# A change to a kernel

A Trainium2 kernel in raw Bass for eight cores. Each change is traced through the code before it is run; then its result is given, and at the end why.

## The inputs

The reference program's inputs, by name, type and shape, before any split over the cores:

~~~text
L0_attn_x: float32 [16, 1024, 256]
L0_attn_W_ret: float32 [256, 256]
L0_attn_b_ret: float32 [256]
L0_attn_ln1_scale: float32 [256]
L0_attn_ln1_bias: float32 [256]
L0_attn_W1: float32 [256, 1024]
L0_attn_b1: float32 [1024]
L0_attn_W2: float32 [1024, 256]
L0_attn_b2: float32 [256]
L0_attn_ln2_scale: float32 [256]
L0_attn_ln2_bias: float32 [256]
L0_ffn_W_fc: float32 [1024, 256]
L0_ffn_ln_w: float32 [1024]
L0_ffn_ln_b: float32 [1024]
L0_ffn_W_proj: float32 [256, 1024]
~~~

## The kernel

This version passes the check below. Parts that the changes do not touch are left out, as marked.

~~~python
from contextlib import ExitStack
import concourse.bass as bass
from concourse import mybir
F32 = mybir.dt.float32
F16 = mybir.dt.float16
U32 = mybir.dt.uint32
ALU = mybir.AluOpType
ACT = mybir.ActivationFunctionType
AX_X = mybir.AxisListType.X
P = 128
H = 256
F = 1024
KC = H // P
FC = F // P
TILES = 4
TOK = TILES * P
HALF = 512
NG = 4
# ... lines 19 to 25 stand in the diff
EPS = 1e-5
COLUMNS, _next = {}, 0
for _name, _width in (("b_ret", KC), ("s1", KC), ("bias1", KC), ("b1", FC), ("ln_w", FC), ("ln_b", FC)):
    COLUMNS[_name] = (_next, _next + _width)
    _next += _width
N_COLUMNS = _next
ROWS = ("s1", "bias1", "b2", "s2", "bias2")
S_RET, S_W1, S_W1_RAW, S_B1, S_BIAS1, S_W2, S_LNW, S_LNB = range(8)
S_GELU = S_W1_RAW
X0T_AT, GATES_AT, STAT1_AT, RET_AT, X2T_AT = 1, 3, 2, 5, 6
VARIANCE_AT, STATX_AT = 4, 2
XHAT_AT = 2
X0T0_AT, GATES0_AT, STATX0_AT = 3, 4, 7
# ... lines 39 to 45 stand in the diff
CENTRE_AT, OUT_AT = 2, {2: (4, 6), 3: (4, None)}
PARTS_AT = 5
def preln_retention_ffn_ternary_kernel(nc, x, W_ret, W1, W2, W_fcT, W_projT, columns, b_rows, out):
    B, S, _ = x.shape
    BLOCKS = B * S // TOK
    assert S == 2 * TOK and BLOCKS == 4
    LAST = BLOCKS - 1
    X1_BY_VECTOR = (0,)
    TAIL = range(1, BLOCKS)
    x_flat = x.rearrange("b s d -> (b s) d")
    out_flat = out.rearrange("b s d -> (b s) d")
    with ExitStack() as ctx:
        def sb(name, shape, dt=F32):
            return ctx.enter_context(nc.sbuf_tensor(name, shape, dt))
        def sem(name):
            return ctx.enter_context(nc.semaphore(name))
        wret_hi, wret_lo = sb("wret_hi", [P, KC, H], F16), sb("wret_lo", [P, KC, H], F16)
        w1_hi, w1_lo = sb("w1_hi", [P, KC, F], F16), sb("w1_lo", [P, KC, F], F16)
        w2_hi, w2_lo = sb("w2_hi", [P, FC, H], F16), sb("w2_lo", [P, FC, H], F16)
        qfc = sb("qfc", [P, KC, F], F16)
        qproj = sb("qproj", [P, FC, H], F16)
        wret_raw, w1_raw = sb("wret_raw", [P, KC, H]), sb("w1_raw", [P, KC, F])
        wfc_raw, wproj_raw = sb("wfc_raw", [P, KC, F]), sb("wproj_raw", [P, FC, H])
# ... lines 69 to 72 left out
        def column(name):
            return cols[:, slice(*COLUMNS[name])]
# ... lines 75 to 80 left out
        abs_sum = sb("abs_sum", [P, 2])
# ... lines 82 to 84 left out
        sq_sum, sq_all = sb("sq_sum", [P, 8]), sb("sq_all", [P, 8])
# ... lines 86 to 90 left out
        x_in, x_bias = sb("x_in", [P, 2, TILES, H]), sb("x_bias", [P, 2, TILES, H])
        x0, hs, xhat = sb("x0", [P, TILES, H]), sb("hs", [P, TILES, H]), sb("xhat", [P, TILES, H])
# ... lines 93 to 99 left out
        xhT_hi, xhT_lo = sb("xhT_hi", [P, KC, TOK], F16), sb("xhT_lo", [P, KC, TOK], F16)
# ... lines 101 to 113 left out
        parts = wret_raw[:].rearrange("p c n -> p (c n)").bitcast(F16).rearrange("p (c m) -> p c m", m=P)
# ... lines 115 to 124 left out
        acc = [ctx.enter_context(nc.psum_tensor(f"acc{j}", [P, 2, H], F32)) for j in range(2)]
        ring = [ctx.enter_context(nc.psum_tensor(f"ring{j}", [P, HALF], F32)) for j in range(NG)]
        front = [ctx.enter_context(nc.psum_tensor(f"front{j}", [P, HALF], F32)) for j in range(2)]
        b1_sums, w2_sums, abs_sums_all = acc[1][:, 0, 0:FC], acc[1][:, 0, FC:FC + 3], acc[0][:, 0, 0:2]
        loaded = {n: sem(f"loaded_{n}") for n in ("W_ret", "W1", "W2", "W_fc", "W_proj", "cols", "rows")}
        constants = sem("constants")
        sums_ret, sums_w1, sums_w2, sums_abs = (sem(n) for n in ("sums_ret", "sums_w1", "sums_w2", "sums_abs"))
        squares_w1 = sem("squares_w1")
        totals_ret, totals_w1, totals_w2, totals_abs = (
            sem(n) for n in ("totals_ret", "totals_w1", "totals_w2", "totals_abs"))
        dve_setup = sem("dve_setup")
        ret_scaled, w1_scaled, w2_scaled = sem("ret_scaled"), sem("w1_scaled"), sem("w2_scaled")
# ... lines 137 to 152 left out
        x0_ready, xbias_ready = sem("x0_ready"), sem("xbias_ready")
        x0_transposed, x0_hi, x0_lo = sem("x0_transposed"), sem("x0_hi"), sem("x0_lo")
        gates_ready, tanh_ready, scan_ready = sem("gates_ready"), sem("tanh_ready"), sem("scan_ready")
        ret_back, hs_ready = sem("ret_back"), sem("hs_ready")
        xhat_first = sem("xhat_first")
        xhat_ready, hmul_done, hres_ready = sem("xhat_ready"), sem("hmul_done"), sem("hres_ready")
        xh_transposed, xh_hi, xh_lo = sem("xh_transposed"), sem("xh_hi"), sem("xh_lo")
        up1, gelu1, g1_hi, g1_lo = sem("up1"), sem("gelu1"), sem("g1_hi"), sem("g1_lo")
        down1, z_ready = sem("down1"), sem("z_ready")
        zn_done, zmul_done, z_shifted, x1_ready = (sem(n) for n in ("zn_done", "zmul_done", "z_shifted", "x1_ready"))
        x2_ready, x1b_ready, gback_ready = sem("x2_ready"), sem("x1b_ready"), sem("gback_ready")
        x2_transposed, x2_hi, x2_lo = sem("x2_transposed"), sem("x2_hi"), sem("x2_lo")
        up2, gelu2 = sem("up2"), sem("gelu2")
        g2_hi, g2_lo, squared = sem("g2_hi"), sem("g2_lo"), sem("squared")
        g_started, g_added, sq_added = sem("g_started"), sem("g_added"), sem("sq_added")
        g_totals, sq_totals, g_means, g_diff = (
            sem(n) for n in ("g_totals", "sq_totals", "g_means", "g_diff"))
        down2, centred, y_ready = sem("down2"), sem("centred"), sem("y_ready")
        moved = sem("moved")
        x0_first = sem("x0_first")
# ... lines 173 to 180 stand in the diff
            return {1: STAT1_FIRST_AT, LAST: STAT1_LATE_AT}.get(k, STAT1_AT)
        def store_tiles(b):
            return 1 if b == LAST else 2
        def x2t_at(k):
            return X2T_FIRST_AT if k == 1 else X2T_AT
        def statx_at(k):
            return {0: STATX0_AT, 1: STATX1_AT}.get(k, STATX_AT)
        def early(k):
            return EARLY if k in (1, LAST) else 0
        def runs(b):
            return 0 <= b < BLOCKS
        def loads_of(b):
            return 16 * (b // 2) if b % 2 == 0 else 16 * (b // 2 + 1)
        @block.sync
        def _(sp):
            def tokens(flat, b, first=0, tiles=TILES):
                return flat[b * TOK + first * P:b * TOK + (first + tiles) * P, :].rearrange("(t p) d -> p t d", p=P)
            def load(b):
                sp.dma_start(x_in[:, b % 2], tokens(x_flat, b)).then_inc(x_loaded[b % 2], 16)
            def weight(dst, src, name):
# ... lines 201 to 207 stand in the diff
            weight(wfc_raw[:], W_fcT, "W_fc")
            sp.dma_start(rows[:].rearrange("p n d -> p (n d)"), b_rows.partition_broadcast(P))\
                .then_inc(loaded["rows"], 16)
            weight(wproj_raw[:], W_projT, "W_proj")
            for k in range(-1, BLOCKS + 2):
                if runs(k + 3) and runs(k + 1):
                    sp.wait_ge(xbias_ready, nth(k + 1, 1, 1))
                    load(k + 3)
                if runs(k - 2):
                    b = k - 2
                    step = store_tiles(b)
                    for t in range(0, TILES, step):
                        sp.wait_ge(y_ready, nth(b, TILES, t + step))
                        sp.dma_start(tokens(out_flat, b, t, step), y[:, b % 2, t:t + step])\
# ... lines 222 to 225 left out
        def _(pool):
# ... lines 227 to 230 left out
            pool.affine_select(out=ident[:], in_=ident[:], compare_op=ALU.not_equal, fill=1.0,
                               base=0, pattern=[[-1, P]], channel_multiplier=1).then_inc(constants, 1)
            pool.memset(expo[:], -0.5).then_inc(constants, 1)
            pool.memset(halves[:], 0.5).then_inc(constants, 1)
            pool.wait_ge(constants, 6)
            def inverse_root(n, b):
                pool.wait_ge(st_ready[n], nth(b, 1, 1))
                pool.tensor_tensor(rstd[n][:], var_eps[n][:], expo[:], ALU.pow).then_inc(rs_done[n], 1)
                pool.wait_ge(rs_done[n], nth(b, 1, 1))
            def normalise(dst, src, n, done, first=0):
                for t in range(first, TILES):
                    last = pool.tensor_scalar(dst[:, t], src[:, t], neg_mean[n][:, t:t + 1],
                                              rstd[n][:, t:t + 1], ALU.add, ALU.mult)
                last.then_inc(done, 1)
# ... lines 245 to 253 stand in the diff
                    .then_inc(w1_lo_rest, 1)
            def gate_roots(b):
                inverse_root("g", b)
                pool.tensor_scalar(g_back[:], rstd["g"][:], gate_back[:, 0:1], None, ALU.mult)\
                    .then_inc(gback_ready, 1)
            def add_bias(b):
                pool.tensor_tensor(x_bias[:, b % 2], x_in[:, b % 2], over_tiles(bias2_row), ALU.add)\
                    .then_inc(xbias_ready, 1)
            def add_square(b, c):
                pool.wait_ge(squared, nth(b, FC, c + 1))
                if c > 1:
                    pool.wait_ge(sq_added, nth(b, FC - 1, c - 1))
                total = g_sum[b % 2][:, 1]
# ... lines 267 to 272 stand in the diff
                pool.tensor_tensor(h_res[:, b % 2], xhat[:], over_tiles(s1_row), ALU.mult).then_inc(hmul_done, 1)
                pool.wait_ge(hmul_done, nth(b, 1, 1))
                pool.tensor_tensor(h_res[:, b % 2], h_res[:, b % 2], over_tiles(hbias_row), ALU.add)\
                    .then_inc(hres_ready, 1)
            def x2_out(b):
                inverse_root("1", b)
                normalise(x2, x1_of[b], "1", x2_ready)
            def add_row(b):
                pool.wait_ge(x2_ready, nth(b, 1, 1))
                if b == 0:
                    pool.wait_ge(ternary_rows_ready, 2)
                pool.tensor_tensor(x1_of[b], x1_of[b], over_tiles(bp_row), ALU.add).then_inc(x1b_ready, 1)
            def zero_and_picks():
                pool.wait_ge(wret_lo_done, 1)
# ... lines 287 to 292 left out
            def z_normalised(k):
                inverse_root("z", k)
                normalise(x1_of[k], z, "z", zn_done)
# ... lines 296 to 301 left out
            def hidden_normalised(b):
                inverse_root("h", b)
                normalise(xhat, hs, "h", xhat_ready)
            def next_x(b):
                inverse_root("x", b)
                normalise(x0, x_in[:, b % 2], "x", x0_ready)
# ... lines 308 to 311 left out
            def first_layers():
# ... lines 313 to 315 left out
                inverse_root("z", 0)
# ... lines 317 to 336 left out
            def second_layers():
# ... lines 338 to 342 left out
                    if c == 4:
                        z_to_x1(LAST)
                for c in range(1, FC):
                    add_square(2, c)
                    if c == 2:
                        gate_roots(1)
                    if c == 3:
                        x2_out(LAST)
                for c in range(1, FC):
                    add_square(LAST, c)
                    if c == 1:
                        gate_roots(2)
                    if c == 3:
                        add_row(LAST)
# ... lines 357 to 370 stand in the diff
            pool.wait_ge(xhat_first, 1)
            residual(0)
            first_layers()
# ... lines 374 to 379 stand in the diff
            def high_parts(b, dst, transposed, done):
                for m in range(KC):
                    act.wait_ge(transposed, nth(b, KC, m + 1))
                    act.activation(dst[:, m], front[m][:], ACT.Copy).then_inc(done, 1)
            def gates_tanh(b):
                for m in range(KC):
                    act.wait_ge(gates_ready, nth(b, KC, m + 1))
                    act.activation(tanh[:, m], front[m][:], ACT.Tanh, bias=bret_half[:, m:m + 1],
                                   scale=ret_scale[:, 0:1]).then_inc(tanh_ready, 1)
            def abs_sums(n):
                act.wait_ge(loaded[("W_fc", "W_proj")[n]], 16)
                act.activation(scratch[n], (wfc_raw, wproj_raw)[n][:].rearrange("p c d -> p (c d)"), ACT.Abs,
                               accum_out=abs_sum[:, n:n + 1]).then_inc(sums_abs, 1)
            def below(n):
# ... lines 394 to 399 left out
            def w2_high(half):
                cut = slice(half * FC // 2, (half + 1) * FC // 2)
                act.activation(w2_hi[:, cut], w2_raw[:, cut], ACT.Copy, scale=part_inv[:, S_W2:S_W2 + 1])\
                    .then_inc(w2_hi_done, 1)
            def gelu_second(b, c):
                g = ring[c % NG]
                act.wait_ge(up2, nth(b, FC, c + 1))
                act.activation(g[:], g[:], ACT.Gelu, scale=1.0 / NORM_SCALE).then_inc(gelu2, 1)
            def squares(b, c):
# ... lines 409 to 417 left out
                act.activation(dst, ring[c % NG][:], ACT.Square).then_inc(squared, 1)
            def start_sum(b):
                if b >= 2:
                    act.wait_ge(g_totals, nth(b - 2, 1, 1))
                act.activation(g_sum[b % 2][:, 0], ring[0][:], ACT.Copy).then_inc(g_started, 1)
# ... lines 423 to 428 left out
                                   acc[j][:].rearrange("p t d -> p (t d)"), ACT.Copy).then_inc(moved, 1)
            def gelu_and_high(k, c):
                g = ring[c % NG]
                act.wait_ge(up1, nth(k, FC, c + 1))
                act.activation(g[:], g[:], ACT.Gelu_apprx_tanh, bias=b1_full[:, c:c + 1],
                               scale=w1_scale[:, 0:1]).then_inc(gelu1, 1)
                act.wait_ge(gelu1, nth(k, FC, c + 1))
                act.activation(g1T_hi[:, c], g[:], ACT.Copy, scale=part_inv[:, S_GELU:S_GELU + 1])\
                    .then_inc(g1_hi, 1)
            def step(k):
                for c in range(FC):
                    if runs(k):
                        gelu_and_high(k, c)
                    if k == 0 and c == 0:
# ... lines 443 to 449 stand in the diff
                    if c == x2t_at(k) and k in (1, 2):
                        high_parts(k - 1, x2T[(k - 1) % 2][0], x2_transposed, x2_hi)
                for c in range(FC):
                    if k == 1:
                        second(k - 1, c)
                    if c == (XHAT_AT if k == 1 else 0) and runs(k + 1):
                        high_parts(k + 1, xhT_hi, xh_transposed, xh_hi)
            def second(b, c):
                gelu_second(b, c)
                act.wait_ge(gelu2, nth(b, FC, c + 1))
                act.activation(g2T_hi[:, c], ring[c % NG][:], ACT.Copy, scale=gate_col[:, c:c + 1])\
                    .then_inc(g2_hi, 1)
                squares(b, c)
                if c == 0:
                    start_sum(b)
            def second_layers():
                for b in TAIL:
                    for c in range(FC):
                        second(b, c)
                        if c == 0 and b > 1:
                            product_out(b - 1)
                        if c == X2T_SECOND_AT.get(b):
                            high_parts(b + 1, x2T[(b + 1) % 2][0], x2_transposed, x2_hi)
            act.wait_ge(loaded["W_ret"], 16)
            act.activation(square[:, 0], wret_raw[:].rearrange("p c n -> p (c n)"), ACT.Square,
                           accum_out=sq_sum[:, S_RET:S_RET + 1]).then_inc(sums_ret, 1)
            act.wait_ge(ret_scaled, 1)
# ... lines 477 to 488 stand in the diff
            act.wait_ge(w1_scaled, 2)
# ... lines 490 to 498 stand in the diff
            for k in range(BLOCKS):
                step(k)
            second_layers()
        @block.vector
        def _(dve):
            count = [0]
            def go(instruction):
                count[0] += 1
                instruction.then_inc(dve_setup, 1)
            def settle():
                dve.wait_ge(dve_setup, count[0])
            def link(instruction):
                go(instruction)
                settle()
            def small_columns():
                dve.wait_ge(loaded["cols"], 16)
                for n, name in enumerate(("b1", "bias1", "ln_w", "ln_b")):
                    go(dve.tensor_reduce(out=small[:, n:n + 1], in_=column(name), axis=AX_X, op=ALU.max,
                                         apply_absolute_value=True))
                go(dve.tensor_tensor(s1_sq[:], column("s1"), column("s1"), ALU.mult))
                link(dve.tensor_scalar(bret_half[:], column("b_ret"), 0.5, None, ALU.mult))
                go(dve.tensor_tensor(sq_sum[:, S_B1:S_BIAS1 + 1], small[:, 0:2], small[:, 0:2], ALU.mult))
                link(dve.tensor_tensor(sq_sum[:, S_LNW:S_LNB + 1], small[:, 2:4], small[:, 2:4], ALU.mult))
# ... lines 522 to 531 left out
            def retention_scale():
                dve.wait_ge(totals_ret, 1)
                power_roots(slice(S_RET, S_RET + 1), ring[0][:, 0:1])
                powers(slice(S_RET, S_RET + 1), ret_scaled, 1)
                dve.tensor_scalar(ret_scale[:], pow2[:, S_RET:S_RET + 1], 0.5 / (NORM_SCALE * PART_SCALE), None,
                                  ALU.mult).then_inc(ret_scaled, 1)
            def retention_low():
                dve.wait_ge(wret_hi_done, 1)
                dve.scalar_tensor_tensor(wret_lo[:], wret_raw[:], part_inv[:, S_RET:S_RET + 1], wret_hi[:],
                                         ALU.mult, ALU.subtract).then_inc(wret_lo_done, 1)
            def w1_squares():
                dve.wait_ge(sums_w1, KC)
                link(dve.tensor_tensor(w1s_sq[:], w1_sq[:], s1_sq[:], ALU.mult))
                for n, src in ((S_W1, w1s_sq), (S_W1_RAW, w1_sq)):
                    dve.tensor_reduce(out=sq_sum[:, n:n + 1], in_=src[:], axis=AX_X, op=ALU.add)\
                        .then_inc(squares_w1, 1)
            def w1_root():
                dve.wait_ge(totals_w1, 1)
                power_roots(slice(S_W1, S_W1 + 1), ring[2][:, 0:1])
            def w1_scales():
                powers(slice(S_W1, S_W1 + 1), w1_scaled, 1)
                dve.tensor_scalar(w1_inv[:], column("s1"), part_inv[:, S_W1:S_W1 + 1], None, ALU.mult)\
                    .then_inc(w1_scaled, 1)
                link(dve.tensor_scalar(w1_scale[:], pow2[:, S_W1:S_W1 + 1], 1.0 / (NORM_SCALE * PART_SCALE), None,
                                       ALU.mult))
            def w1_low():
                dve.wait_ge(w1_hi_done, 1)
                dve.scalar_tensor_tensor(w1_lo[:, 0], w1_raw[:, 0], w1_inv[:, 0:1], w1_hi[:, 0],
                                         ALU.mult, ALU.subtract).then_inc(w1_lo_done, 1)
            def hidden_sums():
                go(dve.tensor_copy(sq_all[:, S_W1_RAW:S_BIAS1 + 1], ring[2][:, 1:4]))
                go(dve.tensor_copy(w1s_total[:], ring[2][:, 0:1]))
            def hidden_scales():
                dve.wait_ge(totals_w2, 1)
                gelu_sq = sq_all[:, S_GELU:S_GELU + 1]
                settle()
                go(dve.tensor_copy(sq_all[:, S_W2:S_LNB + 1], w2_sums))
                link(dve.tensor_tensor(gelu_sq, gelu_sq, sq_all[:, S_BIAS1:S_BIAS1 + 1], ALU.mult))
                link(dve.tensor_scalar(gelu_sq, gelu_sq, float(KC), sq_all[:, S_B1:S_B1 + 1], ALU.mult, ALU.add))
                link(dve.scalar_tensor_tensor(gelu_sq, w1s_total[:], float(H), gelu_sq, ALU.mult, ALU.add))
                power_roots(slice(S_GELU, S_LNB + 1), sq_all[:, S_GELU:S_LNB + 1])
                powers(slice(S_GELU, S_LNB + 1), w2_scaled, 1)
                dve.wait_ge(b1_products, 1)
                dve.tensor_tensor(b1_full[:], b1_sums, column("b1"), ALU.add).then_inc(b1_ready, 1)
            def thresholds():
                dve.wait_ge(totals_abs, 1)
                dve.tensor_scalar(thr[:], abs_sums_all, 0.5 / (H * F), 0.5e-6, ALU.mult, ALU.add)\
                    .then_inc(abs_read, 1)
                dve.wait_ge(abs_read, 1)
                dve.tensor_scalar(nthr[:], thr[:], -1.0, None, ALU.mult).then_inc(nthr_ready, 1)
# ... lines 582 to 590 left out
            def w2_low(half):
                dve.wait_ge(w2_hi_done, half + 1)
                cut = slice(half * FC // 2, (half + 1) * FC // 2)
                dve.scalar_tensor_tensor(w2_lo[:, cut], w2_raw[:, cut], part_inv[:, S_W2:S_W2 + 1], w2_hi[:, cut],
                                         ALU.mult, ALU.subtract).then_inc(w2_lo_done, 1)
            def bias_rows():
                dve.wait_ge(loaded["rows"], 16)
                dve.tensor_scalar(s1_row, s1_row, 1.0 / NORM_SCALE, None, ALU.mult).then_inc(rows_ready, 1)
                dve.tensor_tensor(hbias_row, hbias_row, b2_row, ALU.add).then_inc(rows_ready, 1)
            def ternary(n, half):
                raw, dst = ((wfc_raw, qfc), (wproj_raw, qproj))[n]
                cut = slice(half * raw.shape[1] // 2, (half + 1) * raw.shape[1] // 2)
                flat, flat_dst = (t[:, cut].rearrange("p c d -> p (c d)") for t in (raw, dst))
                dve.wait_ge(below_done[n], 1)
                dve.scalar_tensor_tensor(flat_dst, flat, thr[:, n:n + 1], scratch[n][:, half * F:(half + 1) * F],
# ... lines 606 to 648 left out
            def moments_x(b):
                dve.wait_ge(x_loaded[b % 2], loads_of(b))
                moments("x", x_in[:, b % 2])
            def aggregate_x(b):
                if b > 0:
                    dve.wait_ge(x0_ready, nth(b - 1, 1, 1))
                aggregate("x", b, NORM_SCALE ** -2, EPS * NORM_SCALE ** -2)
            def normalise(b, dst, src, n, done, tiles=TILES):
                dve.wait_ge(rs_done[n], nth(b, 1, 1))
                for t in range(tiles):
                    last = dve.tensor_scalar(dst[:, t], src[:, t], neg_mean[n][:, t:t + 1],
                                             rstd[n][:, t:t + 1], ALU.add, ALU.mult)
                last.then_inc(done, 1)
# ... lines 662 to 665 left out
            def scan(b, chunks=range(KC)):
                for m in chunks:
                    dve.wait_ge(tanh_ready, nth(b, KC, m + 1))
                    dve.tensor_tensor_scan(ret[:, b % 2, m], halves[:], tanh[:, m],
                                           -2.0 if b % 2 == 0 else ret[:, 0, m, TOK - 1:TOK],
                                           ALU.mult, ALU.add).then_inc(scan_ready, 1)
            def residual_in(b):
                for j in range(2):
                    dve.wait_ge(ret_back, nth(b, 2, j + 1))
                    dve.scalar_tensor_tensor(hs[:, 2 * j:2 * j + 2].rearrange("p t d -> p (t d)"),
                                             front[j][:], NORM_SCALE / 4,
                                             x0[:, 2 * j:2 * j + 2].rearrange("p t d -> p (t d)"),
                                             ALU.mult, ALU.add).then_inc(hs_ready, 1)
                dve.wait_ge(hs_ready, nth(b, 2, 2))
                statistics("h", b, hs, NORM_SCALE ** -2, EPS)
            def gate_means(b):
                dve.wait_ge(g_totals, nth(b, 1, 1))
                dve.tensor_scalar(neg_mean_g[:], front[0][:, 0:TILES], -1.0 / F, None, ALU.mult).then_inc(g_means, 1)
                dve.wait_ge(g_means, nth(b, 2, 1))
                dve.tensor_tensor(mean2[:], neg_mean_g[:], neg_mean_g[:], ALU.mult).then_inc(g_means, 1)
            def centre(b, first=0, tiles=TILES):
                if first == 0:
                    dve.wait_ge(g_means, nth(b, 2, 2))
# ... lines 689 to 702 left out
            def variance_g(b):
                dve.wait_ge(sq_totals, nth(b, 1, 1))
                dve.wait_ge(g_means, nth(b, 2, 2))
                dve.scalar_tensor_tensor(mean_sq[:], front[1][:, 0:TILES], 1.0 / F, mean2[:], ALU.mult, ALU.subtract)\
# ... lines 707 to 716 left out
            def add_gates(b, c):
# ... lines 718 to 723 left out
                dve.tensor_tensor(total, ring[c % NG][:], total, ALU.add).then_inc(g_added, 1)
            def low_gates(b, c):
# ... lines 726 to 729 left out
                dve.scalar_tensor_tensor(g2T_lo[:, c], ring[c % NG][:], gate_col[:, c:c + 1],
# ... lines 731 to 777 left out
                finish_out(LAST - 1, 1)
                gate_means(LAST)
                centre(LAST, 0, 1)
                variance_g(LAST)
                centre(LAST, 1, TILES - 1)
                for j in range(2):
                    finish_out(LAST, j)
            def step(k):
                if k == 2:
                    finish(k - 2)
                for c in range(FC):
                    if runs(k):
                        dve.wait_ge(g1_hi, nth(k, FC, c + 1))
                        dve.scalar_tensor_tensor(g1T_lo[:, c], ring[c % NG][:], part_inv[:, S_GELU:S_GELU + 1],
# ... lines 792 to 798 stand in the diff
                    if c == statx_at(k) and runs(k + 2):
                        moments_x(k + 2)
                        aggregate_x(k + 2)
                    if k == 1 and c == X1_FIRST_AT:
                        first_normalised(k - 1)
                    if c == stat1_at(k) and runs(k - 1):
                        statistics_1(k - 1)
                    for part in setup_parts.get((k, c), ()):
                        part()
                    if c == RET_AT and runs(k + 1):
                        residual_in(k + 1)
                    if c == x2t_at(k) and k in (1, 2):
                        low_parts(k - 1, *x2T[(k - 1) % 2], x2_hi, x2_lo)
                if k in (0, 2):
                    low_parts(k + 1, xhT_hi, xhT_lo, xh_hi, xh_lo)
                first_out(k)
                if k == 1:
                    statistics_z(k)
                    for c in range(FC):
                        low_gates(k - 1, c)
                        if c > 0:
                            add_gates(k - 1, c)
                        if c == XHAT_AT:
                            low_parts(k + 1, xhT_hi, xhT_lo, xh_hi, xh_lo)
                            three_parts()
                        if c == PARTS_AT:
                            copy_parts()
                    ternary_rows()
                if k == 2:
                    for j in range(2):
# ... lines 829 to 861 stand in the diff
        @block.tensor
        def _(pe):
            def keep_warm(n, bank=acc[0][:].rearrange("p t d -> p (t d)")):
                for j in range(n):
                    pe.matmul(bank, warm[:, 0:P], warm[:], start=True, stop=True)
            def transposes(src, done):
                for m in range(KC):
                    for t in range(TILES):
                        last = pe.transpose(front[m][:, t * P:(t + 1) * P], src[:, t, m * P:(m + 1) * P], ident[:])
                    last.then_inc(done, 1)
            def over_partitions(dst, src, done):
                pe.matmul(dst, ones[:], src, start=True, stop=True).then_inc(done, 1)
            def bias_products(c0, c1):
                for c in range(c0, c1):
# ... lines 876 to 894 left out
            def retention_back(b):
                for m in range(KC):
                    pe.wait_ge(scan_ready, nth(b, KC, m + 1))
                    for t in range(TILES):
                        if m == 0 and t == TILES // 2:
                            pe.wait_ge(tanh_ready, nth(b, KC, KC))
                        mm = pe.transpose(front[t // 2][:, (t % 2) * H + m * P:(t % 2) * H + (m + 1) * P],
                                          ret[:, b % 2, m, t * P:(t + 1) * P], ident[:])
                        if m == KC - 1 and t % 2:
                            mm.then_inc(ret_back, 1)
# ... lines 905 to 911 left out
            def up_first(k, c):
                cols_c = slice(c * P, (c + 1) * P)
# ... lines 914 to 917 left out
                for kc in range(KC):
                    if c == 0:
                        pe.wait_ge(xh_hi, nth(k, KC, kc + 1))
                        if k == 0:
                            pe.wait_ge((w1_lo_done, w1_lo_rest)[kc], 1)
                    products(ring[c % NG][:], ((w1_hi[:, kc, cols_c], xhT_hi[:, kc]),
                                               (w1_lo[:, kc, cols_c], xhT_hi[:, kc])), first=kc == 0, last=False)
                for kc in range(KC):
                    if c == 0:
                        pe.wait_ge(xh_lo, nth(k, KC, kc + 1))
                    mm = products(ring[c % NG][:], ((w1_hi[:, kc, cols_c], xhT_lo[:, kc]),),
                                  first=False, last=kc == KC - 1)
                mm.then_inc(up1, 1)
            def down_first(k, c):
                pe.wait_ge(g1_lo, nth(k, FC, c + 1))
                for t in range(TILES):
                    toks = slice(t * P, (t + 1) * P)
# ... lines 935 to 940 left out
            def up_second(b, c):
# ... lines 942 to 947 left out
                products(ring[c % NG][:], [
# ... lines 949 to 956 left out
            def down_second(b, c):
                pe.wait_ge(g2_lo, nth(b, FC, c + 1))
                for t in range(TILES):
                    toks = slice(t * P, (t + 1) * P)
                    mm = products(acc[t // 2][:, t % 2], ((g2T_hi[:, c, toks], qproj[:, c]),
                                                          (g2T_lo[:, c, toks], qproj[:, c])),
                                  first=c == 0 and t % 2 == 0, last=c == FC - 1, skip_group_check=True)
                if c == FC - 1:
                    mm.then_inc(down2, 1)
            def part_products():
                pe.wait_ge(xh_lo, nth(2, KC, KC))
                pe.wait_ge(parts_ready, 2)
                for c in range(FC):
                    last = pe.matmul(front[0][:, 0:H], parts[:, c], qproj[:, c], start=(c == 0), stop=(c == FC - 1))
                last.then_inc(part_sums, 1)
            def part_rows_out():
                pe.wait_ge(picks_ready, 2)
                pe.wait_ge(parts_copied, 1)
# ... lines 975 to 990 stand in the diff
                            pe.wait_ge(w2_lo_done, 1 + (c - LAG) // (FC // 2))
                        down_first(k, c - LAG)
                    if c == 0 and k == 2:
                        pe.wait_ge(ternary_rows_ready, 2)
                        totals(k - 2, 0)
# ... lines 996 to 1006 stand in the diff
                        if k == 2:
                            pe.wait_ge(g_diff, nth(k - 2, 1, 1))
                        retention_back(k + 1)
                    if c == x2t_at(k) and k in (1, 2):
                        pe.wait_ge(hs_ready, nth(k + 1, 2, 2))
                        pe.wait_ge(x2_ready, nth(k - 1, 1, 1))
                        transposes(x2, x2_transposed)
                    if k == 0 and c == FC + LAG - 1:
                        pe.wait_ge(xhat_ready, nth(1, 1, 1))
                        transposes(xhat, xh_transposed)
                    if k == 2 and c == FC + LAG - 2:
                        pe.wait_ge(x2_lo, nth(1, KC, KC))
                        pe.wait_ge(xhat_ready, nth(3, 1, 1))
                        transposes(xhat, xh_transposed)
# ... lines 1021 to 1026 left out
                if k == 1:
                    for c in range(early(k), FC + LAG2):
# ... lines 1029 to 1037 left out
                        if c == XHAT_AT:
                            pe.wait_ge(xhat_ready, nth(k + 1, 1, 1))
                            transposes(xhat, xh_transposed)
# ... lines 1041 to 1060 left out
                        up_second(b, c)
                    if n >= LAG2:
                        if n == len(chunks) + LAG2 - 1:
                            pe.wait_ge(g_diff, nth(LAST - 1, 1, 1))
                            totals(LAST, 1)
                        down_second(done, c_done)
                    if n < len(chunks) and c == X2T_SECOND_AT.get(b):
                        if b == 2:
                            pe.wait_ge(g_diff, nth(b - 1, 1, 1))
                        pe.wait_ge(x2_ready, nth(b + 1, 1, 1))
                        transposes(x2, x2_transposed)
                totals(LAST, 0)
            pe.wait_ge(constants, 1)
            keep_warm(WARM_START)
# ... lines 1075 to 1105 stand in the diff
CORES = 8
AS_THEY_ARE = ("L0_attn_W_ret", "L0_attn_W1", "L0_attn_W2")
TRANSPOSED = ("L0_ffn_W_fc", "L0_ffn_W_proj")
AS_COLUMNS = ("L0_attn_b_ret", "L0_attn_ln1_scale", "L0_attn_ln1_bias", "L0_attn_b1", "L0_ffn_ln_w", "L0_ffn_ln_b")
AS_ROWS = ("L0_attn_ln1_scale", "L0_attn_ln1_bias", "L0_attn_b2", "L0_attn_ln2_scale", "L0_attn_ln2_bias")
def kernel(**inputs):
    import numpy as np
    import concourse.bacc as bacc
    from concourse.bass_utils import run_bass_kernel_spmd
    x = np.asarray(inputs["L0_attn_x"])
    per_core = x.shape[0] // CORES
    shared = {name: np.ascontiguousarray(inputs[name]) for name in AS_THEY_ARE}
    shared |= {name: np.ascontiguousarray(np.asarray(inputs[name]).T) for name in TRANSPOSED}
    shared["columns"] = np.ascontiguousarray(
# ... lines 1120 to 1129 left out
~~~

## The check

Each version is built for the chip and then run in the instruction-level simulator with its race detector on. The run must end, and the outputs must be finite and agree with the reference within bounds. A version can fail by a data race, a semaphore race, a deadlock, NaN or inf, wrong values, a read of memory that it has not written, or a refusal by the build. The simulator fills memory that was never written with NaN and refuses most reads of bytes that still belong to an earlier tile.

## Change 1, to the kernel above

~~~diff
--- before.py
+++ after.py
@@ -19,7 +19,7 @@
 LAG, LAG2 = 3, 3
 EARLY, EARLY1 = 2, 1
 SQ = 3
-WARM_START, WARM_X0, WARM_PARTS, WARM_RET, WARM_SUMS, WARM_XHAT = 11, 9, 5, 7, 2, 2
+WARM_START, WARM_PARTS, WARM_SCAN, WARM_RET, WARM_XHAT = 16, 6, 4, 8, 2
 NORM_SCALE = 2.0 ** 10
 PART_SCALE = 2.0 ** 14
 GATE_SCALE = 2.0 ** 6
@@ -39,7 +39,7 @@
 X1_FIRST_AT, STAT1_FIRST_AT, STATX1_AT, X2T_FIRST_AT = 2, 3, 7, 7
 STAT1_LATE_AT = 5
 BIAS_FIRST = 2
-BELOW_AT = (1, 5)
+BELOW_AT = (2, 6)
 BY_VECTOR = 3
 STAT1_LAST_AT = 1
 X2T_SECOND_AT = {1: 3, 2: 7}
@@ -173,8 +173,6 @@
         block = ctx.enter_context(nc.Block())
         def nth(b, per, n):
             return b * per + n
-        def x0t_at(k):
-            return X0T0_AT if k == 0 else X0T_AT
         def gates_at(k):
             return GATES0_AT if k == 0 else GATES_AT
         def stat1_at(k):
@@ -201,7 +199,6 @@
                 sp.dma_start(dst, src.rearrange("(c p) d -> p c d", p=P)).then_inc(loaded[name], 16)
             for j in range(2):
                 sp.dma_start(x_in[:, 0, 2 * j:2 * j + 2], tokens(x_flat, 0, 2 * j, 2)).then_inc(x_first[j], 16)
-            weight(wret_raw[:], W_ret, "W_ret")
             weight(w1_raw[:], W1, "W1")
             load(1)
             weight(w2_raw, W2, "W2")
@@ -245,9 +242,14 @@
             def over_tiles(row):
                 return row[:, None, :].to_broadcast([P, TILES, H])
             def w1_low(half):
+                w1_low_product(half)
+                w1_low_difference(half)
+            def w1_low_product(half):
                 cut = slice(half * F // 2, (half + 1) * F // 2)
                 pool.tensor_scalar(w1_product[:, cut], w1_raw[:, 1, cut], w1_inv[:, 1:2], None, ALU.mult)\
                     .then_inc(w1_product_done, 1)
+            def w1_low_difference(half):
+                cut = slice(half * F // 2, (half + 1) * F // 2)
                 pool.wait_ge(w1_product_done, half + 1)
                 pool.wait_ge(w1_hi_done, KC)
                 pool.tensor_tensor(w1_lo[:, 1, cut], w1_product[:, cut], w1_hi[:, 1, cut], ALU.subtract)\
@@ -267,6 +269,8 @@
                 pool.tensor_tensor(total, total, square[:, (c - 1) % SQ], ALU.add).then_inc(sq_added, 1)
             def first_bias(b):
                 pool.wait_ge(st_ready["x"], nth(b, 1, 1))
+                if b == 1:
+                    pool.wait_ge(x0_first, 2)
                 add_bias(b)
             def residual(b):
                 pool.wait_ge(xhat_ready, nth(b, 1, 1))
@@ -357,14 +361,16 @@
                 gate_roots(LAST)
             inverse_root("x", 0)
             normalise(x0, x_in[:, 0], "x", x0_ready, BY_VECTOR)
+            inverse_root("h", 0)
+            normalise(xhat, hs, "h", xhat_ready, BY_VECTOR)
             pool.wait_ge(w1_scaled, 2)
             pool.wait_ge(sums_w1, KC)
             w1_low(0)
-            inverse_root("h", 0)
-            normalise(xhat, hs, "h", xhat_ready, BY_VECTOR)
-            w1_low(1)
+            w1_low_product(1)
             inverse_root("x", 1)
-            normalise(x0, x_in[:, 1], "x", x0_ready)
+            pool.wait_ge(hs_ready, 2)
+            normalise(x0, x_in[:, 1], "x", x0_ready, BY_VECTOR)
+            w1_low_difference(1)
             pool.wait_ge(loaded["rows"], 16)
             add_bias(0)
             pool.wait_ge(rows_ready, 2)
@@ -374,6 +380,7 @@
             second_layers()
         @block.scalar
         def _(act):
+            act.dma_start(wret_raw[:], W_ret.rearrange("(c p) d -> p c d", p=P)).then_inc(loaded["W_ret"], 16)
             act.dma_start(cols[:], columns).then_inc(loaded["cols"], 16)
             act.wait_ge(constants, 2)
             act.activation(warm_act[:], ones[:, 0:1], ACT.Gelu_apprx_tanh)
@@ -443,7 +450,7 @@
                         w2_high(1)
                     if k == 0 and c in BELOW_AT:
                         below(BELOW_AT.index(c))
-                    if c == x0t_at(k) and runs(k + 1):
+                    if c == X0T_AT and runs(k + 1):
                         high_parts(k + 1, x0T_hi, x0_transposed, x0_hi)
                     if c == gates_at(k) and runs(k + 1):
                         gates_tanh(k + 1)
@@ -477,12 +484,12 @@
             act.activation(wret_hi[:], wret_raw[:], ACT.Copy, scale=part_inv[:, S_RET:S_RET + 1])\
                 .then_inc(wret_hi_done, 1)
             high_parts(0, x0T_hi, x0_transposed, x0_hi)
+            act.wait_ge(ret_scaled, 2)
+            gates_tanh(0)
             act.wait_ge(loaded["W1"], 16)
             for kc in range(KC):
                 act.activation(w1_junk[:, kc], w1_raw[:, kc], ACT.Square, accum_out=w1_sq[:, kc:kc + 1])\
                     .then_inc(sums_w1, 1)
-            act.wait_ge(ret_scaled, 2)
-            gates_tanh(0)
             act.wait_ge(loaded["W2"], 16)
             act.activation(w2_junk, w2_raw.rearrange("p c n -> p (c n)"), ACT.Square,
                            accum_out=sq_sum[:, S_W2:S_W2 + 1]).then_inc(sums_w2, 1)
@@ -490,9 +497,9 @@
             for kc in range(KC):
                 act.activation(w1_hi[:, kc], w1_raw[:, kc], ACT.Copy, scale=w1_inv[:, kc:kc + 1])\
                     .then_inc(w1_hi_done, 1)
+            high_parts(0, xhT_hi, xh_transposed, xh_hi)
             for n in range(2):
                 abs_sums(n)
-            high_parts(0, xhT_hi, xh_transposed, xh_hi)
             act.wait_ge(w2_scaled, 1)
             w2_high(0)
             act.wait_ge(b1_ready, 1)
@@ -792,7 +799,7 @@
                                                  g1T_hi[:, c], ALU.mult, ALU.subtract).then_inc(g1_lo, 1)
                     if c == VARIANCE_AT and k == 2:
                         variance_g(k - 2)
-                    if c == x0t_at(k) and runs(k + 1):
+                    if c == X0T_AT and runs(k + 1):
                         low_parts(k + 1, x0T_hi, x0T_lo, x0_hi, x0_lo)
                     if c == gates_at(k) and runs(k + 1):
                         scan(k + 1)
@@ -829,33 +836,33 @@
                         finish_out(k - 2, j)
                 if k != 1:
                     statistics_z(k)
-            small_columns()
             for j in range(2):
                 dve.wait_ge(x_first[j], 16)
                 for t in (2 * j, 2 * j + 1):
                     last = dve.bn_stats(bn["x"][:, t], x_in[:, 0, t])
             last.then_inc(bn_done["x"], 1)
             aggregate_x(0)
+            small_columns()
+            normalise(0, x0, x_in[:, 0], "x", x0_first, BY_VECTOR)
             retention_scale()
-            normalise(0, x0, x_in[:, 0], "x", x0_first, BY_VECTOR)
             retention_low()
             low_parts(0, x0T_hi, x0T_lo, x0_hi, x0_lo)
+            scan(0)
+            residual_in(0)
+            w1_squares()
+            w1_root()
+            w1_scales()
+            normalise(0, xhat, hs, "h", xhat_first, BY_VECTOR)
+            w1_low()
             moments_x(1)
-            w1_squares()
-            scan(0, (0,))
-            w1_root()
-            scan(0, (1,))
-            w1_scales()
-            residual_in(0)
-            hidden_sums()
-            w1_low()
-            normalise(0, xhat, hs, "h", xhat_first, BY_VECTOR)
-            hidden_scales()
             low_parts(0, xhT_hi, xhT_lo, xh_hi, xh_lo)
             aggregate_x(1)
-            thresholds()
+            hidden_sums()
+            hidden_scales()
+            normalise(1, x0, x_in[:, 1], "x", x0_first, BY_VECTOR)
             w2_scales()
             w2_low(0)
+            thresholds()
             for k in range(BLOCKS):
                 step(k)
             second_layers()
@@ -975,16 +982,27 @@
                 pe.matmul(front[1][:, 0:H], pick_cs, part_rows, start=True, stop=True)
                 pe.matmul(front[1][:, H:2 * H], pick_bp, part_rows, start=True, stop=True)\
                     .then_inc(part_totals, 1)
+            def next_x0(k):
+                if k == 2:
+                    pe.wait_ge(g_means, nth(k - 2, 2, 1))
+                if k == 0:
+                    pe.wait_ge(x0_first, 2)
+                pe.wait_ge(x0_ready, nth(k + 1, 1, 1))
+                transposes(x0, x0_transposed)
             def starts_early(k):
                 return k == 2
             def step(k):
                 for c in range(FC + LAG):
                     if c < FC and runs(k) and not (c < EARLY1 and starts_early(k)):
                         up_first(k, c)
+                    if k == 0 and c == X0T0_AT:
+                        next_x0(k)
                     if c >= LAG and runs(k):
                         if c == LAG and k == 2:
                             pe.wait_ge(centred, nth(k - 2, 1, 1))
                         if k == 0 and c == LAG:
+                            pe.wait_ge(sums_abs, 2)
+                            over_partitions(abs_sums_all, abs_sum[:], totals_abs)
                             pe.wait_ge(b1_ready, 1)
                             pe.wait_ge(abs_read, 1)
                         if k == 0 and (c - LAG) % (FC // 2) == 0:
@@ -996,11 +1014,8 @@
                     if c == VARIANCE_AT and k == 2:
                         pe.wait_ge(tanh_ready, nth(k + 1, KC, KC))
                         totals(k - 2, 1)
-                    if c == x0t_at(k) and runs(k + 1):
-                        if k == 2:
-                            pe.wait_ge(g_means, nth(k - 2, 2, 1))
-                        pe.wait_ge(x0_ready, nth(k + 1, 1, 1))
-                        transposes(x0, x0_transposed)
+                    if c == X0T_AT and k in (1, 2):
+                        next_x0(k)
                     if c == gates_at(k) and runs(k + 1):
                         gates(k + 1)
                     if c == RET_AT and runs(k + 1):
@@ -1075,31 +1090,28 @@
             pe.wait_ge(constants, 6)
             pe.wait_ge(sums_ret, 1)
             over_partitions(ring[0][:, 0:1], sq_sum[:, S_RET:S_RET + 1], totals_ret)
-            keep_warm(WARM_X0)
             pe.wait_ge(x0_first, 1)
             pe.wait_ge(x0_ready, 1)
             transposes(x0, x0_transposed)
             keep_warm(WARM_PARTS)
             pe.wait_ge(wret_lo_done, 1)
             gates(0)
-            pe.wait_ge(squares_w1, 2)
-            over_partitions(ring[2][:, 0:4], sq_sum[:, S_W1:S_BIAS1 + 1], totals_w1)
+            keep_warm(WARM_SCAN)
+            retention_back(0)
             pe.wait_ge(loaded["W1"], 16)
             pe.wait_ge(loaded["cols"], 16)
             bias_products(0, BIAS_FIRST)
-            retention_back(0)
+            pe.wait_ge(squares_w1, 2)
+            over_partitions(ring[2][:, 0:4], sq_sum[:, S_W1:S_BIAS1 + 1], totals_w1)
             for c in range(BIAS_FIRST, FC, 3):
                 keep_warm(WARM_RET)
                 bias_products(c, c + 3)
             pe.wait_ge(sums_w2, 1)
             over_partitions(w2_sums, sq_sum[:, S_W2:S_LNB + 1], totals_w2)
-            keep_warm(WARM_SUMS)
             pe.wait_ge(xhat_first, 1)
             pe.wait_ge(xhat_ready, 1)
             transposes(xhat, xh_transposed)
             keep_warm(WARM_XHAT)
-            pe.wait_ge(sums_abs, 2)
-            over_partitions(abs_sums_all, abs_sum[:], totals_abs)
             for k in range(BLOCKS):
                 step(k)
             second_layers()
~~~

### Trace

1. Hunks in order.
- Warm-up constants change. `BELOW_AT` becomes (2, 6). `x0t_at` goes.
- The W_ret load moves from the sync queue to the scalar queue.
- Pool `w1_low` splits into product and difference. `first_bias(1)` gains `x0_first >= 2`. xhat tile 3 of block 0 moves ahead of W1 work, and x0 of block 1 is shared with Vector.
- ACT now does the high parts of x0 block 1 at c=1, `gates_tanh(0)` before the W1 squares, and the xhT high parts before `abs_sums`.
- The Vector prologue is reordered, touching `x0`, `xhat`, `ring[0]`, `ring[2]`, `acc[0]` and `acc[1]`.
- PE gets `next_x0` at c=3 in step 0. `totals_abs` moves into step 0 at c=3. `retention_back(0)` moves ahead of the W1 totals.

2. W_ret load. `act.dma_start(wret_raw[:], ...).then_inc(loaded["W_ret"], 16)` replaces the sync load, with the same buffer and count. ACT later executes `act.wait_ge(loaded["W_ret"], 16)`. A plain load from ACT is legal. There is one increment of 16 and one wait of 16, so it closes.

3. Can gates use `bret_half` before it is written? Vector runs `small_columns()`, whose `link(...)` settles `bret_half`, before `retention_scale()` raises `ret_scaled` to 2. ACT waits `ret_scaled >= 2` before `gates_tanh(0)`. The `sq_sum` columns 3, 4 and above are also written before `w1_squares()` raises `squares_w1` to 2, which PE awaits before both W1 and W2 sums. Closed.

4. Early retention. PE issues `gates(0)`, warm matmuls into `acc[0]`, then `retention_back(0)` into `front`. Overwriting `front[0]` needs tanh 0 finished: `scan_ready >= 1` follows `tanh_ready >= 1`. At m=0, t=2 PE waits `tanh_ready >= 2` before `front[1]`. `residual_in(0)` waits `ret_back` 1 and 2. W1 totals need `squares_w1 >= 2`, which needs ACT's `sums_w1 >= 2`, issued after tanh 0 and 1. Nothing in that chain waits back on W1 totals, so there is no cycle.

5. xhat of block 0. Pool `inverse_root("h", 0)` waits `st_ready["h"] >= 1` from `residual_in(0)`, now reached before `w1_root()`. Pool writes tile 3 and Vector tiles 0 to 2 after `rs_done["h"] >= 1`. PE waits `xhat_first >= 1` and `xhat_ready >= 1`. Pool then waits `w1_scaled >= 2`, raised by Vector without needing Pool beyond that root. Closed.

6. x0 of block 1: does either writer overtake a reader of block 0? Vector's write of tiles 0 to 2 follows `residual_in(0)`, which itself waits `hs_ready >= 2`. Pool's tile 3 follows `pool.wait_ge(hs_ready, 2)`. The block 0 transposes were complete before the gates. The counts are 1 after block 0 and 2 after block 1. `x_in[:, 1]` is protected from `load(3)` by the new `x0_first >= 2` in `first_bias(1)`; its call site is left out.

7. `front` in `next_x0(0)`. At c=3 PE transposes into both front banks. The earlier xhat transposes there are read by ACT and Vector. At c=0, PE waited `xh_hi` and `xh_lo` up to 2, so those readers have ended. ACT at c=1 waits for `x0_transposed`. PE reaches c=3 using rings 0 to 3 for the first time in the loop, and `next_x0` stands before the `down_first` waits, so no cycle shows.

8. `totals_abs`. PE step 0, c=3: after `sums_abs >= 2`, it writes `acc[0][:, 0, 0:2]`, then waits `b1_ready` and `abs_read`. Vector runs `hidden_scales()`, `normalise(1, ...)`, `w2_scales()`, `w2_low(0)`, then `thresholds()`. `w2_low(0)` needs ACT's `w2_high(0)`, which follows `w2_scaled`. Pool's x0 root needs only `aggregate_x(1)`. All of these come without `totals_abs`. `down_first` writes `acc[0]` after `abs_read`. Closed.

9. `ring[2]`. PE writes the W1 totals there: `over_partitions(ring[2][:, 0:4], ...)`. Vector reads column 0 in `w1_root()`, and later everything in `hidden_sums()`: `tensor_copy(sq_all[...], ring[2][:, 1:4])` and `tensor_copy(w1s_total[:], ring[2][:, 0:1])`. The next writer is `up_first(0, 2)` into `ring[c % NG]` = `ring[2]`. What keeps that matmul behind the two reads?
Before the change, Vector order was `hidden_sums`, `w1_low`, xhat normalise, `hidden_scales`, `low_parts(0, xhT...)`. PE's `xh_lo >= 2` at c=0 therefore stood for a Vector point after the copies.
After it, the order is `w1_low`, `moments_x(1)`, `low_parts(0, xhT...)`, `aggregate_x(1)`, then `hidden_sums()`. Both `xh_lo` increments now precede the copies.

10. PE's waits between the W1 totals and `up_first(0, 2)`, by value:
- `sums_w2 >= 1`, `xhat_first >= 1` and `xhat_ready >= 1` precede the reads.
- `xh_hi` 1, 2 come from ACT after `w1_hi`, which needs only `w1_scaled`.
- `w1_lo_done >= 1` is raised in `w1_low()`, before the reads.
- `w1_lo_rest >= 1` is raised by Pool after `w1_scaled` and `w1_hi_done`.
- `xh_lo` 1, 2 come before the reads, as shown.
The waits implied by the copies (`dve_setup`, then `w2_scaled` and `b1_ready`) are met by PE only through `b1_ready` at c=3, one trip too late. `next_x0`, with `x0_first >= 2`, is also at c=3 and after `up_first(0, 3)`.
Lines 914 to 917 in `up_first` are left out. They are untouched, and the old order needed no wait there for this bank; no printed line supplies the edge.

11. How far apart are the accesses? Vector must finish `aggregate_x(1)` and start two copies. PE streams six 512-column products for c=0 and six for c=1, then opens `ring[2]`. Vector may often get there first, but no semaphore says so. If PE wins, sums are overwritten and the bank sees TensorE writing while VectorE reads. The Trainium skill's PSUM page says such a bank × quadrant overlap must be guarded by a semaphore, since the chip does not arbitrate.

12. Remaining places. `acc[1]`: the W2 totals and b1 products are read in `hidden_scales`, and `down_first` waits `b1_ready`, so that pair stays ordered. `w1_low_difference(1)` still follows its product and `w1_hi_done >= 2`. `BELOW_AT` (2, 6) against `setup_parts` cannot be checked fully, as its lines are left out; the four-bank ring gives PE slack there.

13. Weighing. No deadlock or missing writer appears. The unordered pair is Vector's `hidden_sums()` read of `ring[2]` against PE's `up_first(0, 2)` write, present on every schedule as a missing edge. The forecast is that the race detector reports it. The residual doubt lies in the four unseen lines.

Verdict before the run: it fails with a data race (chance of passing: 12 in 100).

### Result

The version failed with a data race.

~~~text
PsumBankConflict: PSUM bank conflict (core 0): DVE READ(ring2) and the earlier PE WRITE(ring2) both use PSUM bank 4, partitions 0-31, and nothing orders them: the earlier instruction is PE instruction #117 and engine DVE is only synchronized with PE instructions through #97.
Prior Instruction I-1690 :  PE Matmult out=[dt.float32@ring2_set:[[512, 128], [1, 512]]] in=[dt.float16@xhT_lo_set+512:[[1024, 128], [1, 512]], dt.float16@w1_hi_set+1280:[[2048, 128], [1, 128]]] start_tensor_calc=False stop_tensor_calc=True tile_size=(128, 128) tile_position=(0, 0)  update:S[up1]++1
Current Instruction I-897 : DVE TensorCopy out=[dt.float32@sq_all_set+2:[[8, 128], [1, 3]]] in=[dt.float32@ring2_set+1:[[512, 128], [1, 3]]]  update:S[dve_setup]++1
~~~

## Trying a fix

Steps 9 and 10 found this fault. PE #117 reads `w1_hi` at 1280 = 1024 + 2 × 128, the last product of `up_first(0, 2)`; I-897 is the first copy in `hidden_sums()`. That call must return before the `xh_lo` increments, which PE awaits at c=0.

~~~diff
--- before.py
+++ after.py
@@ -856,7 +856,7 @@
             w1_low()
             moments_x(1)
+            hidden_sums()
             low_parts(0, xhT_hi, xhT_lo, xh_hi, xh_lo)
             aggregate_x(1)
-            hidden_sums()
             hidden_scales()
             normalise(1, x0, x_in[:, 1], "x", x0_first, BY_VECTOR)
~~~

Both copies now stand before `low_parts` in Vector's in-order stream, so `xh_lo >= 2` places them before `up_first(0, 2)`. They add no new wait and keep the same number of `dve_setup` increments; `hidden_scales()` still settles them. No deadlock follows from the move. The remaining risk is a second fault from the wider reorder, perhaps in the left-out buffer aliases or `setup_parts`. Chance of passing: 83 in 100.

The patched version passed the check.

The run confirms that having both copies ahead of `low_parts` orders the reads before PE's write. It says nothing about timing, and the patched version was not run on a chip. The patch cures the fault with no new wait. It gives up only the copies' late place: the xhT low parts now queue behind them. Anywhere between `w1_root()` and `low_parts` would do, such as before `w1_low()`.

## Why change 1 failed

The rule that decides the case is that different engines on one PSUM bank × quadrant need a semaphore between them. It comes from the Trainium skill's PSUM page and from the message. The passing kernel had `hidden_sums()` ahead of `low_parts`, and Vector's strict FIFO, from the same page, carried the reads into PE's `xh_lo` waits. A chip is harmed too: the copies can take matmul results as the W1 totals, or collide.

The trace in hindsight. The forecast was right, by the true cause. Steps 9 and 10 decided it, and what they say of the `xh_lo` order holds.

Step 10 has one false phrase, "which needs only `w1_scaled`". ACT issues `w1_hi` after `act.wait_ge(loaded["W2"], 16)` and the W2 squares as well. That supplies no edge from Vector's copies, so the finding stands. Step 8's "Pool's x0 root needs only `aggregate_x(1)`" is false in the same way: Pool reaches that root after its wait for `w1_scaled` and after `w1_low(0)`, which awaits `w1_hi_done`. None of these needs `totals_abs`, so no cycle follows. Step 3's "columns 3, 4 and above" wrongly takes in column `S_W2` = 5, which ACT writes after the W1 squares; PE's `sums_w2` wait covers it.

The first result settles the doubt over the left-out lines of `up_first`: they hold no covering wait. On step 11's timing doubt, PE's write came first in that simulated run; the run does not say which comes first on a chip. Step 12 left `BELOW_AT` against `setup_parts` open on unseen lines; the patched version passes with it unchanged.

To carry over. When a change reorders one engine's prologue, take each PSUM read whose place among the engine's semaphore increments changed, and check that some wait, direct or through a chain of engines, still holds the bank's next writer on another engine until that read is done.
